# A change to a kernel

A Trainium2 kernel in raw Bass. Each change is traced through the code before it is run; then its result is given, and at the end why.

## The inputs

From the reference program:

~~~python
kernel_name = 'mk_gnn_preln_d4_gnn_r8_d888a6'
~~~

The reference program's inputs, by name, type and shape:

~~~text
x: float32 [6250, 256]
src: int32 [106250]
dst: int32 [106250]
edge_attr_64: float32 [106250, 64]
edge_weight: float32 [106250]
L0_gnn_fw1: float32 [256, 64]
L0_gnn_fb1: float32 [256]
L0_gnn_fw2: float32 [256, 256]
L0_gnn_fb2: float32 [256]
L0_gnn_w1: float32 [256, 256]
L0_gnn_w2: float32 [256, 256]
L0_gnn_b2: float32 [256]
L0_gnn_w3: float32 [256, 256]
L0_gnn_b3: float32 [256]
L1_gnn_W0: float32 [256, 256]
L1_gnn_att_src0: float32 [1, 8, 32]
L1_gnn_att_dst0: float32 [1, 8, 32]
L1_gnn_b0: float32 [256]
L1_gnn_W1: float32 [64, 256]
L1_gnn_att_src1: float32 [1, 1, 64]
L1_gnn_att_dst1: float32 [1, 1, 64]
L1_gnn_b1: float32 [64]
L2_gnn_W: float32 [256, 256]
L2_gnn_b: float32 [256]
L3_gnn_W1: float32 [256, 64]
L3_gnn_b1: float32 [64]
L3_gnn_g1: float32 [64]
L3_gnn_be1: float32 [64]
L3_gnn_W2: float32 [64, 2]
L3_gnn_b2: float32 [2]
L3_gnn_g2: float32 [2]
L3_gnn_be2: float32 [2]
L3_gnn_Wd: float32 [2, 256]
L3_gnn_bd: float32 [256]
~~~

## The kernel

This version passes the check below. Parts that the changes do not touch are left out, as marked.

~~~python
from contextlib import ExitStack, contextmanager
import concourse.bass as bass
from concourse import mybir
F32 = mybir.dt.float32
I32 = mybir.dt.int32
U32 = mybir.dt.uint32
U8 = mybir.dt.uint8
ALU = mybir.AluOpType
ACT = mybir.ActivationFunctionType
AX = mybir.AxisListType
P = 128
N = 6250
# ... lines 13 to 20 left out
TILES = 832
GT = 4
GROUPS = TILES // GT
NB = 4
ITERS = GROUPS // NB
CT = 4
CN = CT * P
CHUNKS = 13
NT = CHUNKS * CT
NP = CHUNKS * CN
PEEL = 5
PAD_DST = 6300
NW = NP
# ... lines 34 to 36 left out
H3 = 64
OC = 2
# ... lines 39 to 43 left out
EXP_LN = "natural_log_exp_and_others"
EXP_CAP = float(2 ** 60)
# ... lines 46 to 52 stand in the diff
INPUTS = {
    "x": ([NP, D], F32), "src_cols": ([P, TILES], I32), "dst_cols": ([P, TILES], I32),
    "src_runs": ([P, TILES], I32), "dst_flat": ([1, TILES * P + 2], I32), "base_runs": ([P, TILES], I32), "src_flat": ([1, TILES * P], I32),
    "prev_cols": ([P, TILES], I32), "next_cols": ([P, TILES], I32), "ew_cols": ([P, TILES], F32),
    "edge_t": ([GROUPS // 2, P, GT * P], F32),
# ... lines 58 to 61 left out
    "gcn_w1": ([D, H3], F32), "gcn_b1": ([H3], F32), "gcn_g1": ([H3], F32), "gcn_be1": ([H3], F32),
    "gcn_w2": ([H3, OC], F32), "gcn_b2": ([OC], F32), "gcn_g2": ([OC], F32), "gcn_be2": ([OC], F32),
    "gcn_wd": ([OC, D], F32), "gcn_bd": ([D], F32),
}
# ... lines 66 to 72 stand in the diff
    def __init__(self, eng, sem, base=0):
        self.eng, self.sem, self.base, self.n = eng, sem, base, 0
    def link(self, instruction):
        instruction.then_inc(self.sem, 1)
        self.n += 1
        self.eng.wait_ge(self.sem, self.base + self.n)
# ... lines 79 to 81 left out
class Phase:
# ... lines 83 to 91 left out
    def sb(self, name, shape, dtype=F32):
        return self.stack.enter_context(self.nc.sbuf_tensor(f"{self.tag}_{name}", shape, dtype))
    def ps(self, name, cols, rows=P):
        return self.stack.enter_context(self.nc.psum_tensor(f"{self.tag}_{name}", [rows, cols], F32))
    def sem(self, name, free=0):
        s = self.nc.alloc_semaphore(f"{self.tag}_{name}")
        self.sems.append(s)
        if free:
            self.free.append((s, free))
        return s
# ... lines 102 to 144 left out
class Norm:
    def __init__(self, ph, shared, ring=2):
        self.ph, self.nc, self.shared, self.ring = ph, ph.nc, shared, ring
# ... lines 148 to 188 left out
    def relu(self, act, c, used):
        act.wait_ge(self.xT_done, c.n + 3)
        act.wait_ge(used, c.n + 1)
        flat = self.hT[c.p][:, :, :].rearrange("p k n -> p (k n)")
        for lo, hi in BANKS:
# ... lines 194 to 206 left out
def psum_pair(ph, name):
    ps = ph.ps(name, 2 * CT * D)
    return [ps[:, p * CT * D:(p + 1) * CT * D] for p in range(2)]
def wait_stored(eng, ph, stored, c, each=16):
    if not (isinstance(c.k, int) and c.k == 0):
        hold(eng, ph, stored[c.p], c.k * each)
def copy_out(nc, act, ph, O, psO, c, mm_done, stored, o_done):
    act.wait_ge(mm_done, c.n + 3)
    wait_stored(act, ph, stored, c)
    flat = O[c.p][:, :, :].rearrange("p t n -> p (t n)")
    for lo, hi in BANKS:
        last = nc.scalar.activation(flat[:, lo:hi], psO[c.p][:, lo:hi], ACT.Copy)
    last.then_inc(o_done, 1)
def store_out(nc, pool, ph, O, table, c, o_done, stored):
    hold(pool, ph, o_done, c.n + 3)
    pool.dma_start(node_rows(table, c.n), O[c.p][:, :, :]).then_inc(stored[c.p], 16)
def all_stored(pool, stored, each=16):
    for p in range(2):
        pool.wait_ge(stored[p], each * ((CHUNKS + 1 - p) // 2))
# ... lines 226 to 231 left out
def constants(nc, dram, sh):
    with Phase(nc, "const") as ph:
# ... lines 234 to 239 left out
        with nc.Block() as block:
            @block.sync
            def _(sp):
                sp.dma_start(sh["src_sb"][:, :], dram["src_cols"][:, :]).then_inc(loaded, 16)
                sp.dma_start(sh["dst_sb"][:, :], dram["dst_cols"][:, :]).then_inc(loaded, 16)
                sp.dma_start(base_b[:, :], dram["dst_cols"][0:1, :].broadcast_to([P, TILES])).then_inc(loaded, 16)
                sp.wait_ge(loaded, 48)
            @block.gpsimd
            def _(pool):
                nc.gpsimd.iota(iota_i[:, :], [[1, P]], base=0, channel_multiplier=0)
                nc.gpsimd.iota(part_i[:, :], [[0, 1]], base=0, channel_multiplier=1).then_inc(made, 1)
                nc.gpsimd.memset(sh["ident"][:, :], 0.0).then_inc(zeroed, 1)
# ... lines 252 to 257 left out
            def _(dve):
# ... lines 259 to 263 left out
                nc.vector.tensor_scalar(pair_i[:, :], part_i[:, :], 1, None, ALU.logical_shift_right).then_inc(rel_done, 1)
# ... lines 265 to 270 left out
def embed0(nc, dram, sh, acc):
    with Phase(nc, "n0") as ph:
        nm = Norm(ph, sh, AHEAD)
        w = ph.sb("w", [P, KH, D])
        O = pair_of(ph, "O", [P, CT, D])
# ... lines 276 to 284 left out
        stored = [ph.sem(f"stored{p}") for p in range(2)]
# ... lines 286 to 363 left out
def gather_all(nc, pool, ph, sh, table, rows, idx, used, per, idx_done, gathered):
    def indices(it, q):
        nc.gpsimd.tensor_copy(idx[q][:, :], sh["src_sb"][:, bass.ds(it * SEG, SEG)]).then_inc(idx_done, 1)
    def tiles(it, q, more):
        hold(pool, ph, idx_done, it + 1)
        for b in range(NB):
# ... lines 370 to 373 left out
            for t in range(GT):
                j = b * GT + t
                nc.gpsimd.indirect_dma_start(
                    out=rows[r][:, t, :], out_offset=None, in_=table[:, :],
                    in_offset=bass.IndirectOffsetOnAxis(ap=idx[q][:, j:j + 1].bitcast(U32), axis=0),
# ... lines 379 to 395 left out
        self.eng, self.sh, self.lag, self.body = eng, sh, lag, None
# ... lines 397 to 417 left out
def edges_schnet(nc, dram, sh, acc):
    with Phase(nc, "l0") as ph:
# ... lines 420 to 438 left out
        S = ph.sem
        w_in, cut_sem, setup, bias_mm = S("w_in"), S("cut"), S("setup"), S("bias_mm")
# ... lines 441 to 444 left out
        z_done = S("z_done", 3)
# ... lines 446 to 455 left out
        with nc.Block() as block:
            @block.sync
            def _(sp):
# ... lines 459 to 470 left out
                for w in range(2):
                    sp.dma_start(dram["pen_h"].rearrange("(t h) w e -> t h w e", h=HEADS)[:, :, w, :],
                                 dram["pen"][w, :, :].unsqueeze(1).to_broadcast([TILES, HEADS, P])).then_inc(pen_out, 16)
# ... lines 474 to 480 left out
            def _(act):
                act.wait_ge(setup, 1)
                nc.scalar.activation(cut[:, :], cut_f[:, :], ACT.Sin, scale=-PI,
                                     bias=half_pi[:, 0:1]).then_inc(setup, 1)
                act.preload_act_table_set(EXP_LN)
                with act.Fori(0, ITERS) as it:
                    for b in range(NB):
# ... lines 488 to 490 left out
                        act.wait_ge(z_done, g + 4)
# ... lines 492 to 650 left out
def nodes_schnet(nc, dram, sh, acc):
    with Phase(nc, "n1") as ph:
# ... lines 653 to 660 left out
        O = pair_of(ph, "O", [P, CT, D + HEADS])
        A = pair_of(ph, "A", [P, CT, 2 * HEADS])
        psO = psum_pair(ph, "psO")
        S = ph.sem
        w_in, att_zero, bias_mm, bias_done, watt_mm, watt_done = (S(s) for s in (
            "w_in", "att_zero", "bias_mm", "bias_done", "watt_mm", "watt_done"))
        z_done, exp_done, cap_done, ln_done, ssp_done, x_done = (S(s) for s in (
# ... lines 668 to 678 left out
        with nc.Block() as block:
# ... lines 680 to 747 left out
            def _(dve):
# ... lines 749 to 757 left out
                def softplus(c):
                    dve.wait_ge(exp_done, c.n + 1)
                    flat = ssp[c.p][:, :, :].rearrange("p k n -> p (k n)")
# ... lines 761 to 844 left out
def edges_gat(nc, dram, sh, acc):
# ... lines 846 to 849 left out
    with Phase(nc, "l1") as ph:
# ... lines 851 to 881 left out
        S = ph.sem
        acc_zero = S("acc_zero")
        loaded, setup, link_p = S("loaded"), S("setup"), S("link_p")
# ... lines 885 to 893 left out
        scan_done, ends_done, ends_ps = S("scan_done"), S("ends_done"), S("ends_ps")
        first_done, carry_done, carry_ps = S("first_done"), S("carry_done", 1), S("carry_ps", 1)
# ... lines 896 to 905 left out
        one = spare[1][:, 0:TILES]
# ... lines 907 to 910 left out
        with nc.Block() as block:
# ... lines 912 to 935 left out
            def _(pool):
                for n in range(ITERS):
                    r = n % RING
                    for b in range(NB):
                        pool.wait_ge(win_done, (n * NB + b + 1) * GT)
                        for t in range(GT):
                            j = b * GT + t
                            nc.gpsimd.indirect_dma_start(
                                out=rows[r][:, j, :], out_offset=None, in_=dram["tab1"][:, :],
                                in_offset=bass.IndirectOffsetOnAxis(ap=sh["src_sb"][:, n * SEG + j:n * SEG + j + 1].bitcast(U32),
                                                                    axis=0),
# ... lines 947 to 1024 left out
                nc.vector.tensor_reduce(head_of[:, :], sh["ident"][:, :].rearrange("p (t h) -> p h t", h=HEADS), AX.X, ALU.add)
# ... lines 1026 to 1034 left out
                nc.vector.tensor_scalar(minus0[:, :], sh["ident"][:, 0:1], -1.0, None, ALU.mult).then_inc(setup, 1)
# ... lines 1036 to 1163 left out
            def _(pe):
                pe.wait_ge(setup, 1)
                def values(c):
                    pe.wait_ge(src_done, c.n + 1)
                    pe.wait_ge(logits, c.n + 2)
                    nc.tensor.transpose(val_ps, src_v[c.p][:, :], sh["ident"][:, :]).then_inc(val_done, 1)
                def tile_ends(c):
# ... lines 1171 to 1173 left out
                    pe.wait_ge(carry_done, c.n + 1)
                    nc.tensor.matmul(psm[0:HEADS, ends_at:ends_at + 2 * SEG], head_of[:, :],
                                     ends[:, :, :].rearrange("p w t -> p (w t)"), start=True, stop=True).then_inc(ends_ps, 1)
                def carry_lanes(c):
                    pe.wait_ge(carry_done, c.n + 2)
                    pe.wait_ge(lane_done, c.n + 1)
                    nc.tensor.matmul(psm[:, lanes_at:lanes_at + 2 * SEG].rearrange("p (w t) -> p w t", t=SEG), head_t[:, :],
                                     chain[:, :, 0:SEG], start=True, stop=True).then_inc(carry_ps, 1)
                def edge_maxima(c):
                    pe.wait_ge(both_done, c.n + 3)
                    nc.tensor.transpose(val_ps, both[:, :], sh["ident"][:, :]).then_inc(max_ps, 1)
# ... lines 1185 to 1189 left out
                    nc.tensor.matmul(out, lrelu[1 - c.p][:, 1, (SEG - 1) * HEADS:SH], sh["ident"][:, P - 1:P],
                                     start=True, stop=False)
# ... lines 1192 to 1253 left out
def nodes_gat(nc, dram, sh, acc):
    W2 = 2 * HEADS
    DEEP = 3
    with Phase(nc, "n2") as ph:
# ... lines 1258 to 1266 left out
        ps = ph.ps("psU", DEEP * CT * D)
# ... lines 1268 to 1270 left out
        S = ph.sem
# ... lines 1272 to 1288 left out
        with nc.Block() as block:
            @block.sync
            def _(sp):
                sp.dma_start(w[:, :, :], by_half(dram["mean_w"])).then_inc(w_in, 16)
                sp.dma_start(mean_b[:, :], on_all(dram["mean_b"], D)).then_inc(w_in, 16)
                sp.dma_start(dram["deg_row"][:, :], acc[W2:W2 + 1, KH, 0:NP]).then_inc(deg_out, 16)
# ... lines 1295 to 1321 left out
            def _(act):
# ... lines 1323 to 1348 left out
                def relu(n):
                    act.wait_ge(xT_done, n + 1)
                    after(act, mm_done, n - 1)
                    flat = hT[n % 2][:, :, :].rearrange("p k n -> p (k n)")
# ... lines 1353 to 1454 left out
            def _(pe):
                pe.wait_ge(w_in, 32)
                def sums(n):
# ... lines 1458 to 1470 left out
                def turn(n):
# ... lines 1472 to 1489 left out
def edges_rows(nc, dram, sh, tag, table, width, acc, deep, degree=None, split=None):
# ... lines 1491 to 1499 left out
    rows_due = lambda g: 16 * sum(asked[g % ROWS:g + 1:ROWS])
    with Phase(nc, tag) as ph:
        rows = [ph.sb(f"rows{i}", [P, GT, width]) for i in range(ROWS)]
        sel = [ph.sb(f"sel{i}", [P, GT, P]) for i in range(ROWS)]
        if split:
            runs, low, high = (ph.sb(n, [P, TILES], I32) for n in ("runs", "low", "high"))
# ... lines 1506 to 1513 stand in the diff
            upto, upper, ends = ph.sb("upto", [P, P]), ph.sb("upper", [P, NT]), ph.sb("ends", [P, NT])
            deg_in, acc_zero, cols_done, cols_in = ph.sem("deg_in"), ph.sem("acc_zero"), ph.sem("cols_done"), ph.sem("cols_in")
            counted, ranked, rooted, spread, roots = (ph.sem(n) for n in ("counted", "ranked", "rooted", "spread", "roots"))
        psa = ph.ps("psa", deep * GT * wide)
        iota_ps = ph.ps("iota_ps", 512)[:, 0:P]
        S = ph.sem
# ... lines 1520 to 1528 left out
        def fetch_rows(eng, h):
            regs = [eng.alloc_register(f"{tag}_row{h}{i}") for i in range(16)]
            mine = [g for g, (k, i) in turn_of.items() if k == h]
            def indices(i):
                at = (mine[i] * GT + GT - 1) * P
                eng.dma_start(src_r[:, h, i % 2, :], dram["src_flat"][:, at:at + P]).then_inc(src_in[h][i % 2], 16)
            indices(0)
            for i, g in enumerate(mine):
# ... lines 1537 to 1541 left out
                for j in range(0, P, 16):
                    eng.load(regs, src_r[0:1, h, i % 2, j:j + 16])
                    for k, reg in enumerate(regs):
                        row = eng.snap(reg, min_val=0, max_val=NP - 1)
                        eng.dma_start(own[h][i % 2][j + k:j + k + 1, :], table[bass.ds(row, 1), :]).then_inc(row_in[h][i % 2], 16)
        ph.begin()
        with nc.Block() as block:
            if split:
                @block.sync
                def _(sp):
                    sp.dma_start(runs[:, :], dram["src_runs"][:, :]).then_inc(runs_in, 16)
                    for i, (name, part) in enumerate((("lo_row", low_b), ("hi_row", high_b))):
                        sp.wait_ge(bytes_done, i + 3)
                        sp.dma_start(dram[name].rearrange("a (p n) -> (a p) n", p=P), part[:, :]).then_inc(bytes_out, 16)
# ... lines 1556 to 1563 stand in the diff
                            for j in range(NB):
# ... lines 1565 to 1574 stand in the diff
                def _(act):
                    fetch_rows(act, 1)
            if degree:
                @block.sync
                def _(sp):
                    with nc.allow_non_contiguous_dma(reason="one degree for each partition and node tile"):
                        sp.dma_start(deg_c[:, :], dram["deg_row"].rearrange("a (t p) -> p (a t)", p=P)).then_inc(deg_in, 16)
# ... lines 1582 to 1584 left out
                def _(act):
# ... lines 1586 to 1589 left out
                    nc.scalar.activation(dinv_c[:, :], deg_c[:, :], ACT.Sqrt, bias=sh["ones"][:, 0:1]).then_inc(rooted, 1)
# ... lines 1591 to 1596 left out
            def _(pool):
                for g in range(GROUPS):
                    pool.wait_ge(win_done, g + 1)
                    for t in range(asked[g]):
                        tile = g * GT + t
                        nc.gpsimd.indirect_dma_start(
                            out=rows[g % ROWS][:, t, :], out_offset=None, in_=table[:, :],
                            in_offset=bass.IndirectOffsetOnAxis(ap=sh["src_sb"][:, tile:tile + 1].bitcast(U32), axis=0),
                        ).then_inc(gathered[g % ROWS], 16)
            @block.vector
            def _(dve):
                regs = [dve.alloc_register(f"{tag}_base{t}") for t in range(GT)]
                def select(g):
                    dve.wait_ge(win_done, g + 1)
                    col = sh["rel"][:, g * GT:(g + 1) * GT]
                    nc.vector.tensor_tensor(sel[g % ROWS][:, :, :], iota_ps.unsqueeze(1).to_broadcast([P, GT, P]),
                                            col.unsqueeze(2).to_broadcast([P, GT, P]), ALU.is_equal).then_inc(sel_done, 1)
# ... lines 1614 to 1625 left out
                def bytes_of_sources():
                    dve.wait_ge(runs_in, 16)
                    nc.vector.tensor_scalar(low[:, :], runs[:, :], P - 1, None, ALU.bitwise_and).then_inc(bytes_done, 1)
                    nc.vector.tensor_scalar(high[:, :], runs[:, :], 7, None, ALU.logical_shift_right).then_inc(bytes_done, 1)
# ... lines 1630 to 1633 left out
                    nc.vector.memset(prev_l[:, :, :], 0)
                    for r in (first_r, prev_r, last_r):
# ... lines 1636 to 1643 stand in the diff
                    dve.wait_ge(linked, 1)
                    nc.vector.tensor_tensor(one[:, :], one[:, :], cont[:, :], ALU.mult).then_inc(linked, 1)
                    dve.wait_ge(linked, 2)
                def degrees():
# ... lines 1648 to 1655 left out
                    nc.vector.reciprocal(dinv_c[:, :], dinv_c[:, :]).then_inc(cols_in, 1)
# ... lines 1657 to 1661 left out
                    nc.vector.tensor_scalar_max(last_edge[:, :], ends[:, :], 0.0).then_inc(ranked, 1)
# ... lines 1663 to 1679 left out
            def _(pe):
                if degree:
# ... lines 1682 to 1684 left out
                    nc.tensor.matmul(psa[:, NT:2 * NT], sh["ones"][:, :], deg_c[:, :], start=True, stop=True).then_inc(counted, 1)
# ... lines 1686 to 1694 left out
                    pe.wait_ge(roots, CHUNKS)
# ... lines 1696 to 1710 left out
def nodes_mean(nc, dram, sh, acc, acc3, inv, dinv_c):
    DEEP = 4
    with Phase(nc, "n3") as ph:
# ... lines 1714 to 1716 left out
        O = pair_of(ph, "O", [P, CT, H3])
        stats, mv = pair_of(ph, "stats", [P, CT, 6]), pair_of(ph, "mv", [P, CT, 2])
        std, rstd, shift = (pair_of(ph, n, [P, CT]) for n in ("std", "rstd", "shift"))
        ps = ph.ps("psU", DEEP * CT * D)
        psU = [ps[:, r * CT * D:(r + 1) * CT * D] for r in range(DEEP)]
        S = ph.sem
# ... lines 1723 to 1736 left out
        with nc.Block() as block:
            @block.sync
            def _(sp):
# ... lines 1740 to 1752 left out
                for r in range(DEEP):
                    sp.wait_ge(x_stored[r], 16 * ((CHUNKS + DEEP - 1 - r) // DEEP))
            @block.gpsimd
            def _(pool):
                for n in range(CHUNKS):
                    pool.wait_ge(o_done, n + 1)
                    pool.dma_start(node_rows(dram["tab3"], n), O[n % 2][:, :, :]).then_inc(o_stored[n % 2], 16)
                all_stored(pool, o_stored)
            @block.scalar
            def _(act):
                act.preload_act_table_set(EXP_LN)
                def relu(n):
                    act.wait_ge(xT_done, n + 1)
                    after(act, mm_done, n - 1)
                    flat = hT[n % 2][:, :, :].rearrange("p k n -> p (k n)")
# ... lines 1768 to 1770 left out
                def own_columns(n):
                    act.wait_ge(flipped, n + 1)
                    nc.scalar.activation(acc3[:, n * CN:(n + 1) * CN], psU[n % DEEP][0:H3, CN:2 * CN], ACT.Copy).then_inc(copied, 1)
# ... lines 1774 to 1840 left out
            def _(pe):
# ... lines 1842 to 1850 left out
                def turn(n):
# ... lines 1852 to 1885 left out
    for i, lo in enumerate(range(0, N, FMAX)):
        last = nc.vector.bn_stats(stats[:, i, :], acc[:, lo:min(lo + FMAX, N)])
# ... lines 1888 to 1894 left out
def nodes_gcn(nc, dram, sh, dinv, acc3, acc4):
    with Phase(nc, "n4") as ph:
# ... lines 1897 to 1901 left out
        ps = ph.ps("ps", 1024)
        HC = CN // 2
        S = ph.sem
        w_in, link, mv_done, std_done, shift_done, h_done = (S(s) for s in (
            "w_in", "link", "mv_done", "std_done", "shift_done", "h_done"))
# ... lines 1907 to 1909 left out
        with nc.Block() as block:
# ... lines 1911 to 1916 left out
            def _(act):
                act.wait_ge(mv_done, 1)
                nc.scalar.activation(mv[:, 1:2], mv[:, 1:2], ACT.Sqrt, bias=sh["eps"][0:H3, 0:1]).then_inc(std_done, 1)
# ... lines 1920 to 1926 left out
            def _(dve):
                ch = Chain(dve, link)
                dve.wait_ge(w_in, 64)
                batch_norm(nc, dve, ch, acc3, dinv, par[:, 0:1], par[:, 1:2], par[:, 2:3], stats, mv, shift[:, :],
                           mv_done, std_done, H3).then_inc(shift_done, 1)
# ... lines 1932 to 1938 left out
            def _(pe):
                pe.wait_ge(w_in, 64)
                with pe.Fori(0, CHUNKS) as c:
                    for h in range(2):
                        hold(pe, ph, h_done, c * 2 + h + 1)
# ... lines 1944 to 1953 stand in the diff
        minus = ph.sb("minus", [P, 1])
        lo_b = [ph.sb(f"lo_b{i}", [P, SP_N], U8) for i in range(BUFS)]
        hi_b = [ph.sb(f"hi_b{i}", [P, SP_N], U8) for i in range(BUFS)]
# ... lines 1957 to 1959 left out
        scan = ph.sb("scan", [P, QUADS, RUN])
        at_run = ph.sb("at_run", [P, LANES])
        of_col = ph.sb("of_col", [P, OC])
# ... lines 1963 to 1969 stand in the diff
        wd = ph.sb("wd", [P, D])
        par = ph.sb("par", [P, 3, OC])
# ... lines 1972 to 1979 stand in the diff
        bytes_in = [S(f"bytes_in{i}") for i in range(BUFS)]
        dif_done, hot_act, hot_dve = S("dif_done"), S("hot_act", NB - 1), S("hot_dve")
        looked = S("looked", NB)
        masked = S("masked", 2 * NB)
        reduced = S("reduced", 2)
        ends_done, ends_ps, carry_done, carry_ps = S("ends_done"), S("ends_ps"), S("carry_done"), S("carry_ps")
# ... lines 1986 to 1991 stand in the diff
        ph.begin()
        with nc.Block() as block:
            @block.sync
            def _(sp):
                def load(it, q):
                    for buf, name in ((lo_b, "lo_row"), (hi_b, "hi_row")):
                        sp.dma_start(buf[q][:, :], dram[name][:, bass.ds(it * SP_N, SP_N)]
# ... lines 1999 to 2018 stand in the diff
                    sp.dma_start(dram["sums"][at:at + n * RUN, :].rearrange("(g e) c -> g (e c)", e=RUN),
                                 inter[0:n, quad, :, :].rearrange("g e c -> g (e c)")).then_inc(stored, 16)
                for c in range(CHUNKS):
                    sp.wait_ge(o_done, c + 1)
                    sp.dma_start(node_rows(dram["out"], c), X[:, c * CT:(c + 1) * CT, :]).then_inc(out_sem, 16)
# ... lines 2024 to 2031 stand in the diff
                    ).then_inc(fetched, 16)
            @block.scalar
            def _(act):
                act.preload_act_table_set(EXP_LN)
                act.wait_ge(setup, 1)
                def one_hot(it, b):
                    act.wait_ge(dif_done, it * (NB - 1) + b + 1)
# ... lines 2039 to 2045 stand in the diff
                        for b in range(NB - 1):
                            act.wait_ge(hot_act, it * (NB - 1) + b + 1)
# ... lines 2048 to 2052 left out
                for quad in range(QUADS):
                    act.wait_ge(turned, quad + 1)
                    nc.scalar.activation(inter[:, quad, :, 0], psg[0:LANES, quad % 2 * 2 * RUN:quad % 2 * 2 * RUN + RUN],
                                         ACT.Copy).then_inc(copied_a, 1)
                act.wait_ge(var_done, 1)
# ... lines 2058 to 2064 stand in the diff
            @block.vector
            def _(dve):
                ch = Chain(dve, link)
                nc.vector.tensor_scalar(minus[:, :], sh["part"][:, :], -1.0, None, ALU.mult).then_inc(setup, 1)
                nc.vector.memset(pick[:, :], 0.0)
                ch.link(nc.vector.memset(tab[:, :], 0.0))
                for c in range(OC):
                    at = KQ - 1 + c * KQ
                    nc.vector.tensor_reduce(pick[0:W, at:at + 1], sh["ident"][0:W, 0:W].rearrange("p (h c) -> p c h", c=OC)
                                            [:, c:c + 1, :], AX.X, ALU.add)
                dve.wait_ge(tab_mm, 1)
                nc.vector.tensor_copy(tab[:, 0:W], psg[:, 0:W]).then_inc(setup, 1)
                def one_hot(q, turn):
                    b = NB - 1
                    it = turn * BUFS + q
                    dve.wait_ge(bytes_in[q], turn * 32 + 32)
                    dve.wait_ge(looked, it * NB + b + 1)
                    nc.vector.tensor_scalar(hot[b][:, :], lo_b[q][:, b * RUN:(b + 1) * RUN], sh["part"][:, 0:1], None,
                                            ALU.is_equal).then_inc(hot_dve, 1)
                def mask(q, turn, b):
                    it = turn * BUFS + q
                    dve.wait_ge(looked, it * NB + b + 1 + NB)
                    if b == 0:
                        dve.wait_ge(reduced, it + 1)
# ... lines 2089 to 2095 stand in the diff
                            mask(q, turn, b)
                eye = sh["ident"][:, :].rearrange("p (j c k) -> p j c k", j=NB, c=OC)
                nc.vector.tensor_tensor(at_run[:, :].rearrange("p (k j) -> p j k", j=NB), eye[:, :, 0, :], eye[:, :, 1, :], ALU.add)
# ... lines 2099 to 2122 stand in the diff
                for quad in range(QUADS):
                    dve.wait_ge(turned, quad + 1)
                    at = quad % 2 * 2 * RUN + RUN
                    nc.vector.tensor_copy(inter[:, quad, :, 1], psg[0:LANES, at:at + RUN]).then_inc(copied_v, 1)
# ... lines 2127 to 2132 left out
                wide = dinv_c[:, :].unsqueeze(2).to_broadcast([P, NT, OC])
                nc.vector.tensor_tensor(own_y[:, :, :], tab[:, 0:W].rearrange("p (t c) -> p t c", c=OC), wide, ALU.mult)
                ch.link(nc.vector.tensor_tensor(fac[:, :, :], valid[:, :, :], wide, ALU.mult))
                nc.vector.tensor_tensor(fac[:, :, :], fac[:, :, :], has[:, :].unsqueeze(2).to_broadcast([P, NT, OC]), ALU.mult)
                ch.link(nc.vector.tensor_tensor(own_y[:, :, :], own_y[:, :, :],
# ... lines 2138 to 2144 stand in the diff
                ch.link(nc.vector.tensor_reduce(mean[:, :], psg[:, 0:W].rearrange("p (t c) -> p c t", c=OC), AX.X, ALU.add))
                ch.link(nc.vector.tensor_scalar(mean[:, :], mean[:, :], 1.0 / N, None, ALU.mult))
                ch.link(nc.vector.tensor_tensor(dev[:, :, :], node[:, :, :], mean[:, :].unsqueeze(1).to_broadcast([P, NT, OC]),
# ... lines 2148 to 2159 left out
                dve.wait_ge(x_in, 16 * CHUNKS)
# ... lines 2161 to 2166 left out
            def _(pe):
# ... lines 2168 to 2171 left out
                pe.wait_ge(setup, 2)
                def look_up(it, b):
# ... lines 2174 to 2179 left out
                    nc.tensor.matmul(psg[:, b * RUN:(b + 1) * RUN], tab[:, :], hot[b][:, :],
                                     start=True, stop=True).then_inc(looked, 1)
                def reduce(it):
                    quad, k = it // KQ, it % KQ
                    pe.wait_ge(masked, (it + 1) * NB + 2 * NB)
# ... lines 2185 to 2205 stand in the diff
                        pe.wait_ge(copied_a, quad - 1)
                        pe.wait_ge(copied_v, quad - 1)
                    for c in range(OC):
                        at = (quad % 2 * 2 + c) * RUN
                        last = nc.tensor.matmul(psg[0:LANES, at:at + RUN], lanes_of[:, c, :], scan[:, quad, :],
                                                start=True, stop=True)
                    last.then_inc(turned, 1)
                pe.wait_ge(copied_a, QUADS)
                pe.wait_ge(copied_v, QUADS)
                pe.wait_ge(y_done, 1)
                nc.tensor.matmul(psg[:, 0:W], sh["ones"][:, :], node[:, :, :].rearrange("p t c -> p (t c)"),
                                 start=True, stop=True).then_inc(y_sum, 1)
                pe.wait_ge(dev_done, 1)
# ... lines 2219 to 2225 stand in the diff
                                                    sh["ident"][:, :], start=True, stop=True)
                    last.then_inc(z_ps, 1)
# ... lines 2228 to 2234 stand in the diff
                        pe.wait_ge(o_done, c - 1)
                    for t in range(CT):
                        last = nc.tensor.matmul((psg, psv)[c % 2][:, t * RUN:t * RUN + D], z[t * Q:t * Q + OC + 1, c * P:(c + 1) * P],
                                                wd[t * Q:t * Q + OC + 1, :], start=True, stop=True)
                    last.then_inc(mm_done, 1)
def bass_gnn_stack(nc, dram):
    with ExitStack() as ctx:
        def keep(name, shape, dtype=F32):
            return ctx.enter_context(nc.sbuf_tensor(name, shape, dtype))
        sh = {"ident": keep("ident", [P, P]), "iota": keep("iota", [P, P]), "ones": keep("ones", [P, P]),
              "eps": keep("eps", [P, 1]), "part": keep("part", [P, 1]), "pair": keep("pair", [P, 1]), "src_sb": keep("src_sb", [P, TILES], I32),
              "dst_sb": keep("dst_sb", [P, TILES], I32), "rel": keep("rel", [P, TILES])}
        constants(nc, dram, sh)
        with nc.sbuf_tensor("acc0", [P, KH, NW], F32) as acc:
# ... lines 2249 to 2251 left out
        with nc.sbuf_tensor("acc1", [P, PLANES, NW], F32) as acc:
            edges_gat(nc, dram, sh, acc)
            nodes_gat(nc, dram, sh, acc)
        with ExitStack() as last:
            def late(name, shape, dtype=F32):
                return last.enter_context(nc.sbuf_tensor(name, shape, dtype))
            acc4 = late("acc4", [OC, NW])
# ... lines 2259 to 2272 stand in the diff
        out = np.full((rows, *a.shape[1:]), value, a.dtype)
        out[:a.shape[0]] = a
        return out
    def cols(a):
        return np.ascontiguousarray(a.reshape(TILES, P).T)
    a = {k: np.asarray(v) for k, v in i.items()}
    src = padded(a["src"], TILES * P)
    dst = padded(a["dst"], TILES * P, PAD_DST)
    flat = np.concatenate([np.full(1, -1, dst.dtype), dst, np.full(1, -1, dst.dtype)])
# ... lines 2282 to 2302 left out
    dram = {}
    for name, (shape, dtype) in INPUTS.items():
        dram[name] = nc.dram_tensor(f"in_{name}", shape, dtype, kind="ExternalInput").ap()
    for name, shape in SCRATCH.items():
        dram[name] = nc.dram_tensor(f"tmp_{name}", shape, F32).ap()
    for name, shape in SCRATCH_BYTES.items():
        dram[name] = nc.dram_tensor(f"tmp_{name}", shape, U8).ap()
# ... lines 2310 to 2313 left out
~~~

## The check

Each version is built for the chip and then run in the instruction-level simulator with its race detector on. The run must end, and the outputs must be finite and agree with the reference within bounds. A version can fail by a data race, a semaphore race, a deadlock, NaN or inf, wrong values, a read of memory that it has not written, or a refusal by the build. The simulator fills memory that was never written with NaN and refuses most reads of bytes that still belong to an earlier tile.

## Change 1, to the kernel above

~~~diff
--- before.py
+++ after.py
@@ -46,7 +46,11 @@
 SEG = GT * NB
 RUN = GT * P
 LANES = P // OC
-QUADS = -(-GROUPS // LANES)
+LONG = 160
+PAIRS = GROUPS - P * LONG // RUN
+QUADS = -(-PAIRS // LANES)
+CHAIN = max(PAIRS + P, QUADS * LANES)
+LONG_AT = PAIRS * RUN
 KQ = LANES // NB
 Q = P // NB
 BANKS = ((0, 512), (512, 1024))
@@ -66,7 +70,7 @@
 SCRATCH = {
     "tab0": [NP, D], "x1": [NP, D], "tab1": [NP, D + HEADS], "pen": [2, TILES, P], "pen_h": [TILES * HEADS, 2, P], "att_tab": [NW, 2 * HEADS],
     "x2": [NP, D], "tab2": [NP, D], "x3": [NP, D], "tab3": [NP, H3],
-    "deg_row": [1, NP], "sums": [TILES * P, OC],
+    "tab4": [NP, OC], "deg_row": [1, NP], "sums": [TILES * P, OC],
 }
 SCRATCH_BYTES = {"lo_row": [1, TILES * P], "hi_row": [1, TILES * P], "rel_row": [1, TILES * P]}
 class Chain:
@@ -1506,8 +1510,11 @@
             low_b, high_b = ph.sb("low_b", [P, TILES], U8), ph.sb("high_b", [P, TILES], U8)
             runs_in, bytes_done, bytes_out = ph.sem("runs_in"), ph.sem("bytes_done"), ph.sem("bytes_out")
             dst_l, prev_l = ph.sb("dst_l", [P, QUADS, RUN], I32), ph.sb("prev_l", [P, QUADS, RUN], I32)
-            first_r, prev_r, last_r = (ph.sb(n, [OC, QUADS * LANES], I32) for n in ("first_r", "prev_r", "last_r"))
+            first_r, prev_r, last_r = (ph.sb(n, [OC, CHAIN], I32) for n in ("first_r", "prev_r", "last_r"))
+            long_src, long_dst, long_prev, long_lo, long_hi = (ph.sb(f"long_{n}", [P, LONG], I32)
+                                                               for n in ("src", "dst", "prev", "lo", "hi"))
             cleared_l, dst_in, linked = ph.sem("cleared_l"), ph.sem("dst_in"), ph.sem("linked")
+            long_in, long_done = ph.sem("long_in"), ph.sem("long_done")
         if degree:
             dinv_r, inv, last_edge, has, dinv_c = degree
             deg_c = ph.sb("deg_c", [P, NT])
@@ -1556,8 +1563,13 @@
                     sp.wait_ge(bytes_out, 32)
                     sp.wait_ge(cleared_l, 1)
                     flat = dram["dst_flat"]
+                    for off, tile in ((1, long_dst), (0, long_prev)):
+                        sp.dma_start(tile[:, :], flat[:, LONG_AT + off:LONG_AT + off + P * LONG].rearrange("a (p n) -> (a p) n", p=P)
+                                     ).then_inc(long_in, 16)
+                    sp.dma_start(long_src[:, :], dram["src_flat"][:, LONG_AT:LONG_AT + P * LONG].rearrange("a (p n) -> (a p) n", p=P)
+                                 ).then_inc(long_in, 16)
                     for quad in range(QUADS):
-                        k = min(KQ, (GROUPS - quad * LANES) // NB)
+                        k = min(KQ, (PAIRS - quad * LANES) // NB)
                         for off, tile in ((1, dst_l), (0, prev_l)):
                             at = off + quad * LANES * RUN
                             own = flat[:, at:at + k * NB * RUN].rearrange("a (k n) -> (a k) n", n=NB * RUN)
@@ -1565,10 +1577,14 @@
                                 for c in range(OC):
                                     lane = j * Q + c * KQ
                                     sp.dma_start(tile[lane:lane + k, quad, :], own[:, j * RUN:(j + 1) * RUN]).then_inc(dst_in, 16)
-                    for off, tile in ((1, first_r), (0, prev_r), (RUN, last_r)):
+                    for off, tile in ((1, first_r), (0, prev_r), (None, last_r)):
+                        near = RUN if off is None else off
+                        far = LONG_AT + (LONG if off is None else off)
                         for c in range(OC):
                             with nc.allow_non_contiguous_dma(reason="one destination of each run of edges"):
-                                sp.dma_start(tile[c:c + 1, 0:GROUPS], flat[:, off:off + (GROUPS - 1) * RUN + 1:RUN]
+                                sp.dma_start(tile[c:c + 1, 0:PAIRS], flat[:, near:near + (PAIRS - 1) * RUN + 1:RUN]
+                                             ).then_inc(dst_in, 16)
+                                sp.dma_start(tile[c:c + 1, PAIRS:PAIRS + P], flat[:, far:far + (P - 1) * LONG + 1:LONG]
                                              ).then_inc(dst_in, 16)
                     fetch_rows(sp, 0)
                 @block.scalar
@@ -1636,8 +1652,16 @@
                         last = nc.vector.memset(r[:, :], 0)
                     last.then_inc(cleared_l, 1)
                 def same_destination():
-                    keep, one, cont = split
-                    dve.wait_ge(dst_in, 16 * (2 * OC * NB * QUADS + 3 * OC))
+                    keep, one, cont, keep_long, long_row = split
+                    dve.wait_ge(long_in, 48)
+                    nc.vector.tensor_tensor(keep_long[:, :], long_dst[:, :], long_prev[:, :], ALU.is_equal)
+                    nc.vector.tensor_scalar(long_lo[:, :], long_src[:, :], P - 1, None, ALU.bitwise_and)
+                    nc.vector.tensor_scalar(long_hi[:, :], long_src[:, :], 7, None, ALU.logical_shift_right).then_inc(long_done, 1)
+                    dve.wait_ge(long_done, 1)
+                    nc.vector.scalar_tensor_tensor(out=long_row[:, :], in0=long_lo[:, :], scalar=float(NT), in1=long_hi[:, :],
+                                                   op0=ALU.mult, op1=ALU.add).then_inc(long_done, 1)
+                    dve.wait_ge(long_done, 2)
+                    dve.wait_ge(dst_in, 16 * (2 * OC * NB * QUADS + 6 * OC))
                     nc.vector.tensor_tensor(keep[:, :, :], dst_l[:, :, :], prev_l[:, :, :], ALU.is_equal)
                     nc.vector.tensor_tensor(one[:, :], first_r[:, :], last_r[:, :], ALU.is_equal)
                     nc.vector.tensor_tensor(cont[:, :], first_r[:, :], prev_r[:, :], ALU.is_equal).then_inc(linked, 1)
@@ -1944,10 +1968,14 @@
                         hold(pe, ph, o_done, c * 2 + h + 1)
                         nc.tensor.matmul(ps[0:OC, h * 512:h * 512 + HC], w2[:, :], hid[h][:, :],
                                          start=True, stop=True).then_inc(mm_done, 1)
-def edges_pairs(nc, dram, sh, acc4, last_edge, has, dinv_c, keep, one, cont):
+def edges_pairs(nc, dram, sh, acc4, last_edge, has, dinv_c, keep, one, cont, keep_long, long_row):
     W = NT * OC
     SP_N = SEG * P
-    BUFS = 4
+    BUFS = 6
+    TURNS = PAIRS // NB
+    SLABS = -(-CHUNKS // CT)
+    NT_REAL = -(-N // P)
+    WINDOW = 32
     with Phase(nc, "l4") as ph:
         tab = ph.sb("tab", [P, P])
         pick = ph.sb("pick", [P, OC * KQ + KQ - 1])
@@ -1963,7 +1991,9 @@
         lanes_of = ph.sb("lanes_of", [P, OC, LANES])
         col_t = ph.sb("col_t", [OC, P])
         spread = ph.sb("spread", [P, QUADS, LANES])
-        total, carry = ph.sb("total", [OC, QUADS * LANES]), ph.sb("carry", [OC, QUADS * LANES])
+        got, sum_long = ph.sb("got", [P, LONG, OC]), ph.sb("sum_long", [P, LONG, OC])
+        scan_long, into_long = ph.sb("scan_long", [P, OC, LONG]), ph.sb("into_long", [P, OC])
+        total, carry = ph.sb("total", [OC, CHAIN]), ph.sb("carry", [OC, CHAIN])
         into = ph.sb("into", [P, QUADS])
         inter = ph.sb("inter", [LANES, QUADS, RUN, OC])
         X = ph.sb("X", [P, NT, D])
@@ -1972,8 +2002,8 @@
         valid, fac, own_y, node, dev, sq = (ph.sb(n, [P, NT, OC]) for n in ("valid", "fac", "own_y", "node", "dev", "sq"))
         z_in = ph.sb("z_in", [P, NT, OC + 1])
         mean, var, rstd = (ph.sb(n, [P, OC]) for n in ("mean", "var", "rstd"))
-        z = ph.sb("z", [P, QUADS * RUN])
-        psv = ph.ps("psv", QUADS * RUN)
+        z = ph.sb("z", [P, SLABS * RUN])
+        psv = ph.ps("psv", SLABS * RUN)
         psg = ph.ps("psg", NB * RUN)
         S = ph.sem
         link, tab_mm, setup, w_in = S("link"), S("tab_mm"), S("setup"), S("w_in")
@@ -1986,6 +2016,7 @@
         summed, turned, copied_a, copied_v, stored = (S(n) for n in ("summed", "turned", "copied_a", "copied_v", "stored"))
         fetched = S("fetched")
         x_in = S("x_in")
+        tab_out, got_in, long_done = S("tab_out"), S("got_in"), S("long_done")
         y_done, y_sum, dev_done, dev_sum, var_done, log_done, std_done, norm_done = (S(n) for n in (
             "y_done", "y_sum", "dev_done", "dev_sum", "var_done", "log_done", "std_done", "norm_done"))
         z_ps, z_done, mm_done, o_done, out_sem = S("z_ps"), S("z_done"), S("mm_done"), S("o_done"), S("out_sem")
@@ -1999,20 +2030,25 @@
                                      .broadcast_to([P, SP_N])).then_inc(bytes_in[q], 16)
                 for q in range(BUFS):
                     load(q, q)
+                sp.wait_ge(setup, 2)
+                sp.dma_start(dram["tab4"].rearrange("(p t) c -> p (t c)", p=P), tab[:, 0:W]).then_inc(tab_out, 16)
                 for t in range(CT):
                     sp.dma_start(wd[t * Q:t * Q + OC, :], dram["gcn_wd"][:, :]).then_inc(w_in, 16)
                     sp.dma_start(wd[t * Q + OC:t * Q + OC + 1, :], on_all(dram["gcn_bd"], D, 1)).then_inc(w_in, 16)
                 for j, name in enumerate(("gcn_b2", "gcn_g2", "gcn_be2")):
                     sp.dma_start(par[:, j, :], on_all(dram[name], OC)).then_inc(w_in, 16)
-                with sp.Fori(1, ITERS // BUFS) as turn:
+                with sp.Fori(1, TURNS // BUFS) as turn:
                     for q in range(BUFS):
                         it = turn * BUFS + q
                         hold(sp, ph, masked, it * NB - NB)
                         load(it, q)
                 for c in range(CHUNKS):
                     sp.dma_start(X[:, c * CT:(c + 1) * CT, :], node_rows(dram["x3"], c)).then_inc(x_in, 16)
+                sp.wait_ge(long_done, 1)
+                sp.dma_start(dram["sums"][LONG_AT:LONG_AT + P * LONG, :].rearrange("(p n) c -> p (n c)", p=P),
+                             sum_long[:, :, :].rearrange("p n c -> p (n c)")).then_inc(stored, 16)
                 for quad in range(QUADS):
-                    n = min(LANES, GROUPS - quad * LANES)
+                    n = min(LANES, PAIRS - quad * LANES)
                     sp.wait_ge(copied_a, quad + 1)
                     sp.wait_ge(copied_v, quad + 1)
                     at = quad * LANES * RUN
@@ -2024,8 +2060,16 @@
                 sp.wait_ge(out_sem, 16 * CHUNKS)
             @block.gpsimd
             def _(pool):
-                pool.wait_ge(stored, 16 * QUADS)
-                for t in range(NT):
+                pool.wait_ge(tab_out, 16)
+                for e in range(LONG):
+                    if e >= WINDOW and e % (WINDOW // 2) == 0:
+                        pool.wait_ge(got_in, 16 * (e - WINDOW // 2))
+                    nc.gpsimd.indirect_dma_start(
+                        out=got[:, e, :], out_offset=None, in_=dram["tab4"][:, :],
+                        in_offset=bass.IndirectOffsetOnAxis(ap=long_row[:, e:e + 1].bitcast(U32), axis=0),
+                    ).then_inc(got_in, 16)
+                pool.wait_ge(stored, 16 * (QUADS + 1))
+                for t in range(NT_REAL):
                     nc.gpsimd.indirect_dma_start(
                         out=node[:, t, :], out_offset=None, in_=dram["sums"][:, :],
                         in_offset=bass.IndirectOffsetOnAxis(ap=last_edge[:, t:t + 1].bitcast(U32), axis=0),
@@ -2039,7 +2083,7 @@
                     act.wait_ge(looked, it * NB + b + 1)
                     nc.scalar.activation(hot[b][:, :], dif[b][:, :], ACT.Relu, scale=-1.0,
                                          bias=1.0).then_inc(hot_act, 1)
-                with act.Fori(0, ITERS // BUFS) as turn:
+                with act.Fori(0, TURNS // BUFS) as turn:
                     for q in range(BUFS):
                         it = turn * BUFS + q
                         act.wait_ge(bytes_in[q], turn * 32 + 32)
@@ -2058,7 +2102,7 @@
                 nc.scalar.activation(var[:, :], var[:, :], ACT.Ln, bias=sh["eps"][:, 0:1], scale=1.0 / N).then_inc(log_done, 1)
                 act.wait_ge(log_done, 1)
                 nc.scalar.activation(rstd[:, :], var[:, :], ACT.Exp, scale=-0.5).then_inc(std_done, 1)
-                for k in range(QUADS):
+                for k in range(SLABS):
                     act.wait_ge(z_ps, k + 1)
                     n = min(RUN, CHUNKS * P - k * RUN)
                     nc.scalar.activation(z[:, k * RUN:k * RUN + n], psv[:, k * RUN:k * RUN + n], ACT.Copy).then_inc(z_done, 1)
@@ -2089,7 +2133,7 @@
                     nc.vector.scalar_tensor_tensor(out=own[q % 2 * NB + b][:, :], in0=hi_b[q][:, b * RUN:(b + 1) * RUN],
                                                    scalar=sh["pair"][:, 0:1], in1=psg[:, b * RUN:(b + 1) * RUN],
                                                    op0=ALU.is_equal, op1=ALU.mult).then_inc(masked, 1)
-                with dve.Fori(0, ITERS // BUFS) as turn:
+                with dve.Fori(0, TURNS // BUFS) as turn:
                     for q in range(BUFS):
                         one_hot(q, turn)
                         for b in range(NB):
@@ -2099,24 +2143,33 @@
                 for c in range(OC):
                     nc.vector.tensor_copy(lanes_of[:, c, :].rearrange("p (k j) -> p j k", j=NB), eye[:, :, c, :])
                     last = nc.vector.tensor_reduce(of_col[:, c:c + 1], eye[:, :, c, :], AX.XY, ALU.add)
+                nc.vector.memset(node[:, NT_REAL:, :], 0.0)
                 ch.link(last)
-                dve.wait_ge(reduced, ITERS + 2)
+                dve.wait_ge(got_in, 16 * LONG)
+                for c in range(OC):
+                    nc.vector.tensor_tensor_scan(scan_long[:, c, :], keep_long[:, :], got[:, :, c], 0.0, ALU.mult, ALU.add)
+                dve.wait_ge(reduced, TURNS + 2)
                 for quad in range(QUADS):
                     last = nc.vector.tensor_tensor_scan(scan[:, quad, :], keep[:, quad, :], psv[:, quad * RUN:(quad + 1) * RUN],
                                                         0.0, ALU.mult, ALU.add)
                 ch.link(last)
                 nc.vector.tensor_tensor(spread[:, :, :], at_run[:, :].unsqueeze(1).to_broadcast([P, QUADS, LANES]),
                                         scan[:, :, RUN - 1:RUN].to_broadcast([P, QUADS, LANES]), ALU.mult).then_inc(ends_done, 1)
-                dve.wait_ge(ends_ps, 2)
+                dve.wait_ge(ends_ps, 3)
                 nc.vector.tensor_copy(col_t[:, :], psg[0:OC, RUN:RUN + P]).then_inc(carry_done, 1)
-                ch.link(nc.vector.tensor_tensor_scan(total[:, :], one[:, :], psg[0:OC, 0:QUADS * LANES], 0.0, ALU.mult, ALU.add))
+                ch.link(nc.vector.tensor_tensor_scan(total[:, :], one[:, :], psg[0:OC, 0:CHAIN], 0.0, ALU.mult, ALU.add))
                 nc.vector.memset(carry[:, 0:1], 0.0)
-                nc.vector.tensor_tensor(carry[:, 1:], cont[:, 1:], total[:, 0:QUADS * LANES - 1], ALU.mult).then_inc(carry_done, 1)
-                dve.wait_ge(carry_ps, 1)
+                nc.vector.tensor_tensor(carry[:, 1:], cont[:, 1:], total[:, 0:CHAIN - 1], ALU.mult).then_inc(carry_done, 1)
+                dve.wait_ge(carry_ps, 2)
+                nc.vector.tensor_copy(into_long[:, :], psg[:, 2 * RUN + QUADS * LANES:2 * RUN + QUADS * LANES + OC])
                 ch.link(nc.vector.tensor_tensor(spread[:, :, :], at_run[:, :].unsqueeze(1).to_broadcast([P, QUADS, LANES]),
                                                 psg[:, 2 * RUN:2 * RUN + QUADS * LANES].rearrange("p (k g) -> p k g", g=LANES),
                                                 ALU.mult))
                 ch.link(nc.vector.tensor_reduce(into[:, :], spread[:, :, :], AX.X, ALU.add))
+                for c in range(OC):
+                    last = nc.vector.tensor_tensor_scan(sum_long[:, :, c], keep_long[:, :], got[:, :, c], into_long[:, c:c + 1],
+                                                        ALU.mult, ALU.add)
+                last.then_inc(long_done, 1)
                 for quad in range(QUADS):
                     nc.vector.tensor_tensor_scan(scan[:, quad, :], keep[:, quad, :], psv[:, quad * RUN:(quad + 1) * RUN],
                                                  into[:, quad:quad + 1], ALU.mult, ALU.add).then_inc(summed, 1)
@@ -2138,7 +2191,7 @@
                                                 par[:, 0:1, :].to_broadcast([P, NT, OC]), ALU.add))
                 ch.link(nc.vector.tensor_tensor(own_y[:, :, :], own_y[:, :, :], valid[:, :, :], ALU.mult))
                 nc.vector.memset(z_in[:, :, OC:OC + 1], 1.0)
-                dve.wait_ge(fetched, 16 * NT)
+                dve.wait_ge(fetched, 16 * NT_REAL)
                 ch.link(nc.vector.tensor_tensor(node[:, :, :], node[:, :, :], fac[:, :, :], ALU.mult))
                 nc.vector.tensor_tensor(node[:, :, :], node[:, :, :], own_y[:, :, :], ALU.add).then_inc(y_done, 1)
                 dve.wait_ge(y_sum, 1)
@@ -2185,21 +2238,25 @@
                     for j in range(NB):
                         last = nc.tensor.matmul(psv[j * Q:(j + 1) * Q, quad * RUN:(quad + 1) * RUN],
                                                 pick[:, KQ - 1 - k:KQ - 1 - k + OC * KQ], own[it % 2 * NB + j][:, :],
-                                                start=(k == 0), stop=(k == KQ - 1 or it == ITERS - 1))
+                                                start=(k == 0), stop=(k == KQ - 1 or it == TURNS - 1))
                     last.then_inc(reduced, 1)
-                for it in range(ITERS):
+                for it in range(TURNS):
                     for b in range(NB):
                         look_up(it, b)
                     if it:
                         reduce(it - 1)
-                reduce(ITERS - 1)
+                reduce(TURNS - 1)
                 pe.wait_ge(ends_done, 1)
                 nc.tensor.matmul(psg[0:OC, 0:QUADS * LANES], of_col[:, :], spread[:, :, :].rearrange("p k g -> p (k g)"),
                                  start=True, stop=True).then_inc(ends_ps, 1)
+                nc.tensor.matmul(psg[0:OC, PAIRS:PAIRS + P], scan_long[:, :, LONG - 1], sh["ident"][:, :],
+                                 start=True, stop=True).then_inc(ends_ps, 1)
                 nc.tensor.transpose(psg[0:OC, RUN:RUN + P], of_col[:, :], sh["ident"][:, :]).then_inc(ends_ps, 1)
                 pe.wait_ge(carry_done, 2)
-                nc.tensor.matmul(psg[:, 2 * RUN:2 * RUN + QUADS * LANES], col_t[:, :], carry[:, :],
+                nc.tensor.matmul(psg[:, 2 * RUN:2 * RUN + QUADS * LANES], col_t[:, :], carry[:, 0:QUADS * LANES],
                                  start=True, stop=True).then_inc(carry_ps, 1)
+                nc.tensor.matmul(psg[:, 2 * RUN + QUADS * LANES:2 * RUN + QUADS * LANES + OC], carry[:, PAIRS:PAIRS + P],
+                                 sh["ident"][0:OC, 0:OC], start=True, stop=True).then_inc(carry_ps, 1)
                 for quad in range(QUADS):
                     pe.wait_ge(summed, quad + 1)
                     if quad >= 2:
@@ -2219,7 +2276,7 @@
                 nc.tensor.matmul(psg[:, RUN:RUN + W], sh["ones"][:, :], sq[:, :, :].rearrange("p t c -> p (t c)"),
                                  start=True, stop=True).then_inc(dev_sum, 1)
                 pe.wait_ge(norm_done, 1)
-                for k in range(QUADS):
+                for k in range(SLABS):
                     for c in range(k * CT, min(k * CT + CT, CHUNKS)):
                         for t in range(CT):
                             last = nc.tensor.matmul(psv[t * Q:t * Q + OC + 1, c * P:(c + 1) * P], z_in[:, c * CT + t, :],
@@ -2228,7 +2285,7 @@
                 pe.wait_ge(w_in, 16 * (2 * CT + 3))
                 for c in range(CHUNKS):
                     if c == 1:
-                        pe.wait_ge(z_done, QUADS)
+                        pe.wait_ge(z_done, SLABS)
                     else:
                         pe.wait_ge(z_done, c // CT + 1)
                     if c >= 2:
@@ -2259,14 +2316,15 @@
             last_edge = late("last_edge", [P, NT], I32)
             inv, has, dinv_c = late("inv", [P, NT]), late("has", [P, NT]), late("dinv_c", [P, NT])
             keep_on = late("keep_on", [P, QUADS, RUN])
-            one_dst, cont = late("one_dst", [OC, QUADS * LANES]), late("cont", [OC, QUADS * LANES])
+            one_dst, cont = late("one_dst", [OC, CHAIN]), late("cont", [OC, CHAIN])
+            keep_long, long_row = late("keep_long", [P, LONG]), late("long_row", [P, LONG], I32)
             with nc.sbuf_tensor("dinv_r", [H3, NW], F32) as dinv_r, nc.sbuf_tensor("acc3", [H3, NW], F32) as acc3:
                 with nc.sbuf_tensor("acc2", [P, KH, NW], F32) as acc:
                     edges_rows(nc, dram, sh, "l2", dram["tab2"], D, acc, 3, degree=(dinv_r, inv, last_edge, has, dinv_c))
                     nodes_mean(nc, dram, sh, acc, acc3, inv, dinv_c)
-                edges_rows(nc, dram, sh, "l3", dram["tab3"], H3, acc3, 7, split=(keep_on, one_dst, cont))
+                edges_rows(nc, dram, sh, "l3", dram["tab3"], H3, acc3, 7, split=(keep_on, one_dst, cont, keep_long, long_row))
                 nodes_gcn(nc, dram, sh, dinv_r, acc3, acc4)
-            edges_pairs(nc, dram, sh, acc4, last_edge, has, dinv_c, keep_on, one_dst, cont)
+            edges_pairs(nc, dram, sh, acc4, last_edge, has, dinv_c, keep_on, one_dst, cont, keep_long, long_row)
 def layout(i):
     import numpy as np
     def padded(a, rows, value=0):
~~~

### Trace

1. The hunks in order.
 - Constants: LONG=160, PAIRS=208-40=168, QUADS=ceil(168/64)=3 (was 4), CHAIN=296, LONG_AT=86016.
 - Scratch: `tab4` [6656,2].
 - l3: `first_r/prev_r/last_r` widened to CHAIN, five `long_*` tiles, semaphores `long_in` and `long_done`, three more loads, run ends split into near and far, and `keep_long`/`long_row` computed.
 - l4 setup: BUFS 4→6, TURNS=42, SLABS=4, NT_REAL=49, WINDOW=32; new `got`, `sum_long`, `scan_long`, `into_long`; `z` and `psv` sized by SLABS.
 - l4 SP: the `tab4` store, loops by TURNS, the `sum_long` store.
 - l4 Pool: 160 gathers on `got_in`, then 49 gathers on `fetched`.
 - l4 ACT, DVE and PE: loops by TURNS, the long scans, two more small matmuls, final slabs by SLABS.
 - Caller: tiles resized and two added.

2. Run ends. The far slice of `last_r` begins at 86016+160=86176 and its last element is 86176+127*160=106496. `dst_flat` has 106498 columns, so it is in bounds, and that element is dst[106495], the last edge. The near slice for `last_r` reads flat[512], which is dst[511]. `first_r` and `prev_r` are likewise offset 1 and 0. PAIRS+P=296=CHAIN, so every column is filled.

3. Does the count on `dst_in` agree? Per quad there are 2*NB*OC=16 loads, 48 in all; run ends give 3*2*2=12. The wait is 16*(48+6*2)=960, the same 60 loads. Lane counts k are 16, 16 and min(16,40//4)=10, so 168 runs are covered. `long_in` gets three loads and waits 48. Closed.

4. `long_row`: low 7 bits times 52 plus the high bits gives row p*52+t. The store `"(p t) c -> p (t c)"` lays `tab` out with that row number. The int32 values stay below 2^24, so the FP32 ALU is exact. `long_lo` and `long_hi` are waited for through `long_done` 1 before the read. The tiles live in the outer stack and carry into l4 under the same handles.

5. Space. l3 loses 4096 bytes from `dst_l` and `prev_l`, and 2048 from `keep_on`, and gains 3200+480+320+1280: no growth. l4 gains 8192 for byte buffers and about 4200 elsewhere, and loses 2048 (`scan`), 4096 (`inter`) and 256 (`spread`), so it grows about 6 KB per partition. Lines 1957 to 1959 are left out; an estimate with `own`, `hot` and `dif` at 2048 bytes a buffer lies near 198,000 bytes against about 212,992. PSUM is 4+4 banks, which is all eight.

6. Ring of six. The load waits `masked >= it*NB - NB`; with 8 freed at the start this means it-3 iterations masked. Buffer q was last used at it-6, so the wait is stricter than needed. First trip it=6 waits 20: three iterations masked, and their buffers 0 to 2 were loaded up front, so there is no cycle. Last it=41 waits 160. TURNS/BUFS=7 exactly, and 6 is even, so `own[q % 2 * NB + b]` matches `own[it % 2 * NB + j]`.

7. `tab4`. SP waits `setup` 2, raised by the DVE copy into `tab`; that copy needs `tab_mm` only from PE. Pool then waits `tab_out` 16 before the first gather. Closed by `pool.wait_ge(tab_out, 16)`.

8. The window on `got_in`. At e=32 Pool waits 256 with 32 gathers issued; at e=48 it waits 512; at e=144 it waits 2048. Can other gathers' increments meet such a wait? By the Trainium skill's DMA page the 16 engines finish independently, so a partial count names no particular DMA. No data rests on these waits: each gather writes its own column `e`, and DVE reads only after the full `16 * LONG`. It is a throttle. Whether the detector objects to a partial wait with nothing behind it is not shown; it stays a lesser risk.

9. Long scan and chain. `scan_long` is written on DVE before `spread`, whose `ends_done` PE awaits. PE writes psg[0:2,0:192], then psg[0:2,168:296]; columns 168 to 191 overlap, and the second, with `start=True` in PE program order, overwrites them. The transpose goes to bank 1. DVE waits `ends_ps` 3 and reads 296 columns, all written.

10. Carry. Columns 1024:1216 and 1216:1218 share bank 2. The second `start` clears bits but not data, as the skill's PSUM page says, so the first result stays. `carry_ps` 2 covers both. `into_long` is followed by two links before its use as a scalar. `long_done` precedes the SP store; `stored` receives 1+3 increments of 16, matching `16 * (QUADS + 1)`.

11. Node gather. Tiles 49 to 51 are not fetched; `nc.vector.memset(node[:, NT_REAL:, :], 0.0)` fills them, and `fetched` waits 16*49. The pad destination 6300 lies in tile 49, outside the fetch. The bytes are ordered by the many links before `node` is read.

12. `psv` and its readers. In the reduction each iteration's four matmuls write `psv[j*Q:(j+1)*Q, quad*RUN:(quad+1)*RUN]`, 32 rows each, so all 128 rows of a bank. With four quads all four banks were filled. Now quad = it//16 runs 0, 1, 2 for it=0..41, so columns 1536:2048 receive nothing from `reduce`.

13. Who reads columns from 1536? The scans stop at quad 2, column 1535. The ACT loop `for k in range(SLABS)` reaches k=3: n = min(512, 1664-1536)=128, and it reads `psv[:, 1536:1664]` over all 128 partitions. The only printed writes before it are the transposing matmuls for c=12 into `psv[t * Q:t * Q + OC + 1, c * P:(c + 1) * P]`: rows 0-2, 32-34, 64-66 and 96-98. Rows 3-31 of each quadrant are unwritten there.

14. Could a later writer close it? The first output matmuls into `psv`, at c=1, wait `z_done` at SLABS, and those for later odd c follow them in PE program order, so they come after the read. Their 256 columns at t*RUN would cover 1536:1664, but too late. Lines 2168 to 2171 are left out; the printed look-up goes to `psg`, and the table copy reads `psg[:, 0:W]`. For slabs 0 to 2 the stray rows hold old reduction sums, written under the same tensor; slab 3 lost its writer.

15. Does the read matter if those rows of `z` go unused? The final matmul takes only `z[t * Q:t * Q + OC + 1, ...]`, so the result would not change. Yet the ACT instruction itself reads 116 rows that `psv` never wrote; they hold NaN fill or an earlier phase's PSUM contents. The check forbids that read whatever becomes of the copy.

16. Weighing. Step 13 is certain on every schedule. The partial wait of step 8 comes earlier but carries no data and is only possible as a complaint. Counts, chain arithmetic and the ring close. The forecast is a refusal at the ACT copy of slab 3, for reading PSUM that this tensor has not written.

Verdict before the run: it reads memory that it has not written, or goes out of bounds (chance of passing: 13 in 100).

### Result

The version failed with a semaphore race.

~~~text
SemaphoreRace: Pool (I-76775) waits for semaphore $129 l4_got_in >= 256, which can be met by Pool (I-76679) (incremented it to 16), Pool (I-76682) (incremented it to 32), Pool (I-76685) (incremented it to 48), Pool (I-76688) (incremented it to 64), Pool (I-76691) (incremented it to 80), Pool (I-76694) (incremented it to 96), Pool (I-76697) (incremented it to 112), Pool (I-76700) (incremented it to 128), Pool (I-76703) (incremented it to 144), Pool (I-76706) (incremented it to 160), Pool (I-76709) (incremented it to 176), Pool (I-76712) (incremented it to 192), Pool (I-76715) (incremented it to 208), Pool (I-76718) (incremented it to 224), Pool (I-76721) (incremented it to 240), Pool (I-76724) (incremented it to 256) and also by Pool (I-76727) (incremented it to 272), Pool (I-76730) (incremented it to 288), Pool (I-76733) (incremented it to 304), Pool (I-76736) (incremented it to 320), Po
~~~

## Trying a fix

Step 8 located this wait but ranked it a lesser risk: `l4_got_in >= 256` at e=32 can be met by gathers 16 onward (272 to 336 before the message is cut). Alternating two semaphores by half-window makes every wait exact. Step 13's unwritten `psv` slab gets a memset.

~~~diff
--- before.py
+++ after.py
@@ -2017,5 +2017,6 @@
         fetched = S("fetched")
         x_in = S("x_in")
-        tab_out, got_in, long_done = S("tab_out"), S("got_in"), S("long_done")
+        tab_out, long_done = S("tab_out"), S("long_done")
+        got_in = [S(f"got_in{h}") for h in range(2)]
         y_done, y_sum, dev_done, dev_sum, var_done, log_done, std_done, norm_done = (S(n) for n in (
             "y_done", "y_sum", "dev_done", "dev_sum", "var_done", "log_done", "std_done", "norm_done"))
@@ -2064,9 +2065,9 @@
                 for e in range(LONG):
                     if e >= WINDOW and e % (WINDOW // 2) == 0:
-                        pool.wait_ge(got_in, 16 * (e - WINDOW // 2))
+                        pool.wait_ge(got_in[e // (WINDOW // 2) % 2], 16 * (WINDOW // 2) * (e // WINDOW))
                     nc.gpsimd.indirect_dma_start(
                         out=got[:, e, :], out_offset=None, in_=dram["tab4"][:, :],
                         in_offset=bass.IndirectOffsetOnAxis(ap=long_row[:, e:e + 1].bitcast(U32), axis=0),
-                    ).then_inc(got_in, 16)
+                    ).then_inc(got_in[e // (WINDOW // 2) % 2], 16)
                 pool.wait_ge(stored, 16 * (QUADS + 1))
                 for t in range(NT_REAL):
@@ -2145,6 +2146,8 @@
                     last = nc.vector.tensor_reduce(of_col[:, c:c + 1], eye[:, :, c, :], AX.XY, ALU.add)
                 nc.vector.memset(node[:, NT_REAL:, :], 0.0)
+                nc.vector.memset(psv[:, QUADS * RUN:SLABS * RUN], 0.0)
                 ch.link(last)
-                dve.wait_ge(got_in, 16 * LONG)
+                for h in range(2):
+                    dve.wait_ge(got_in[h], 8 * LONG)
                 for c in range(OC):
                     nc.vector.tensor_tensor_scan(scan_long[:, c, :], keep_long[:, :], got[:, :, c], 0.0, ALU.mult, ALU.add)
~~~

At e=32 and 48 each semaphore has exactly 256 issued, at e=64 and 80 exactly 512, and each next half follows its wait; DVE awaits 1280 on both. The memset fills a bank that `reduce` never touches, and `norm_done` orders it before the transposing matmuls. One more semaphore is taken. The remaining risk is the space total, or a fault in the new chain that the race hid. Chance of passing: 77 in 100.

The patched version passed the check.

The pass confirms that the split waits clear the semaphore race, though it was not run on a chip. This cures the fault: at most 32 gathers are outstanding, the bound that the change aimed at. It gives up one more semaphore. The `psv` memset was not tested alone. "`norm_done` orders it" guesses at left-out lines; the printed links and `y_done` already order it before the transposing matmuls. The printed message shows increments up to 320, not 336, before it is cut. The counts of 256 and 512 issued hold for the semaphore that is awaited at that point; at e=48 and 80 the other one already has 256 more.

## Why change 1 failed

The deciding rule is the check's rule for a wait for at least a count on a semaphore that only DMAs raise: an increment that the wait does not count must be ordered after the wait, or after the increments that it does count. Gathers issued before the wait with nothing between them are ordered after neither. Before the change no windowed stream stood here: the node gathers on `fetched` were awaited together at their full count.

On a chip the data is safe: each gather has its own column, and DVE waited for all 2560. The depth is not bounded by these waits, though. By the Trainium skill's DMA page 16 engines finish independently, so these waits alone would let a lagging engine hold all 160 gathers (at e=144 the other fifteen could supply 2160 against 2048). Whether that overflows the descriptor carveout, which the hang page warns of, is not settled.

The trace in hindsight. Step 8 went wrong. It drew correctly from the DMA page that "a partial count names no particular DMA", and then let the absence of a data dependence excuse the wait: "It is a throttle." The check lists "a semaphore race" apart from "a data race". Step 16 then called it "only possible as a complaint", although step 8's counts hold on every schedule and the wait is reached long before the slab read. Its forecast of a refusal at the slab 3 copy therefore named a failure that the run never reached. "It is a throttle" also assumed a bound that the shared count does not give per engine.

Steps 12 to 15 found a second place: the ACT copy of `psv[:, 1536:1664]` after only 12 of 128 rows were written there. The failing run stopped earlier, and the patched version fills columns 1536 to 2047 with `nc.vector.memset(psv[:, QUADS * RUN:SLABS * RUN], 0.0)`, so no run shows whether the check would have refused that read.

To carry over. When a change throttles a stream of DMAs with waits on a semaphore they all share, look for every increment that a wait does not count: unless it is ordered after the wait, or after the increments that the wait does count, it is a semaphore race here even if no data rests on the wait.
